# A change to a kernel

A Trainium2 kernel in raw Bass. Each change is traced through the code before it is run; then its result is given, and at the end why.

## The inputs

The reference program's inputs, by name, type and shape:

~~~text
x: float32 [8, 512, 256]
ctx_1024: float32 [8, 1601, 256]
L0_attn_Wq: float32 [256, 256]
L0_attn_bq: float32 [256]
L0_attn_Wk: float32 [256, 256]
L0_attn_bk: float32 [256]
L0_attn_Wv: float32 [256, 256]
L0_attn_bv: float32 [256]
L0_attn_Wo: float32 [256, 256]
L0_attn_bo: float32 [256]
L0_attn_rel_k: float32 [41, 16]
L0_attn_rel_v: float32 [41, 16]
L0_xattn_wq: float32 [256, 1024]
L0_xattn_wk: float32 [256, 1024]
L0_xattn_wv: float32 [256, 1024]
L0_xattn_wo: float32 [1024, 256]
L0_xattn_bo: float32 [256]
L0_xattn_w1: float32 [256, 1024]
L0_xattn_b1: float32 [1024]
L0_xattn_w2: float32 [1024, 256]
L0_xattn_b2: float32 [256]
L0_xattn_ln1_g: float32 [256]
L0_xattn_ln1_b: float32 [256]
L0_xattn_ln2_g: float32 [256]
L0_xattn_ln2_b: float32 [256]
L0_ffn_w_gate: float32 [704, 256]
L0_ffn_w_up: float32 [704, 256]
L0_ffn_w_down: float32 [256, 704]
~~~

## The kernel

This version passes the check below. Parts that the changes do not touch are left out, as marked.

~~~python
import numpy as np
NB, S, E, H, HD = 8, 512, 256, 16, 16
T = S // 128
MAX_REL = 20
VD = HD + 1
EV = H * VD
BAND = 2 * MAX_REL
NREL = BAND + 1
PAD = MAX_REL
ROW = PAD + S + PAD
WIN = 128 + BAND
FAR = 128 + MAX_REL
NFAR = S - FAR
WP = WIN + NFAR
# ... lines 15 to 24 left out
FF = 704
NFF = (FF + 127) // 128
FLAST = FF - (NFF - 1) * 128
QB = 16
EPS = 1e-5
HG = 4
NG = H // HG
GR = 88
NGR = FF // GR
BIG = 3.0e38
BINADE, TO_ROUND = 0x40800000, 0x0B400000
ROUND = 1.5 * 2.0 ** 22
UNDER = 2.0 ** -24 - 1.0
ARENA = 26976
HC = H // 2
TAB0 = HC * NREL + 5 * 4 * VD + EV + 2 * E
START_MEMSETS = 3
# ... lines 42 to 48 stand in the diff
MP = NM // PASSES
FIRST = -6
MBANKS = (2, 3, 4, 5)
LOADS = ((0, 1), (1, 4), (4, 8), (8, 12), (12, 13))
EQ = HG * 128
SLOTS_AT = {("band", 0): (-6, -5), ("band", 1): (-4,), ("band", 2): (-3,), ("band", 3): (-2,),
            ("wo", 0): (-1,), ("wo", 1): (0,), ("wo", 2): (1,), ("wo", 3): (2,), "ln": (3, 4, 5, 6),
            ("x", -1): (7, 8, 9), ("x", 0): (10, 11, 12), ("x", 1): (13, 14), ("x", 2): (15, 16), ("x", 3): (17, 18),
            "yn": (19, 20, 21), ("h", 1): (22,), ("h", 3): (23,), ("h", 5): (24,), ("h", 7): (25,)}
SLOTS_Q = (0, 0, 0, 1, 1, 1, 2, 2)
NORM_AT = 5
LOADS_K = ((0, 3), (3, 6), (6, 8))
OWN = {"dve_start": 60, "dve_prep": 8, "dve_norm": 2, "dve_scale": 1, "dve_attn": 8, "dve_tail": 63,
       "pool_tail": 4}
def build(nc, bass, mybir, d, out):
# ... lines 64 to 68 left out
    with ctx:
# ... lines 70 to 72 left out
        def sem(name, start=1):
            made = ctx.enter_context(nc.semaphore(name))
            starts.append((made, start))
            return made
# ... lines 77 to 90 left out
        wgT, wuT, wdT = sb("wgT", [128, 2, FF]), sb("wuT", [128, 2, FF]), sb("wdT", [128, NFF, E])
# ... lines 92 to 99 left out
        am, qsc, qrc = (sb(n, [128, 2, FF // QB]) for n in ("am", "qsc", "qrc"))
# ... lines 101 to 103 left out
        arena = sb("arena", [128, ARENA])
        used = [0]
        def carve(n, shape, at=None):
            lo = used[0] if at is None else at
            used[0] = lo + n
            assert used[0] <= ARENA, used[0]
            v = arena[:, lo:lo + n]
            if len(shape) == 2:
                return v.rearrange("p (a b) -> p a b", a=shape[0])
            if len(shape) == 3:
                return v.rearrange("p (a b c) -> p a b c", a=shape[0], b=shape[1])
            return v
# ... lines 116 to 118 left out
        vcur_at = used[0]
        Vcur = carve(T * EV, (T, H, VD))
        ot_at = used[0]
        OT = carve(T * 512, (T, 512))
        far_at = used[0]
        Kfar = carve(H * NFAR // 2, (H * NFAR // 2,)).bitcast(bf16).rearrange("p (h s) -> p h s", h=H)
        band_at = used[0]
        Pband = carve(T * H * BAND, (T, H, BAND))
        only_attn = band_at + T * H * NREL + T * H
        Wz = carve(NFAR + 2 * HG * WP, (NFAR + 2 * HG * WP,), only_attn)
        Wn = Wz[:, NFAR:].rearrange("p (j c) -> p j c", c=WP)
# ... lines 130 to 137 left out
        ctx_at = used[0]
# ... lines 139 to 143 left out
        qparts, kparts = (carve(PARTS * 512, (PARTS * 512,), PARTS * 512 * i).bitcast(bf16)
                          .rearrange("p (i c s) -> p i c s", i=PARTS, c=2) for i in range(2))
        xnT, xn = carve(1024, (2, 512)), carve(1024, (T, E))
        assert used[0] <= H * S // 2 + H * 64
        QT, KT = (carve(1024, (2, S), ot_at + 1024 * i) for i in range(2))
        assert used[0] <= far_at
# ... lines 150 to 157 left out
        hT = carve(4096, (NF, 512), far_at)
        yr = carve(1024, (T, E))
        assert used[0] <= only_attn
        zf = carve(1024, (T, E), vcur_at)
        xq = zf
        gs = carve(2 * FF, (2, FF), only_attn)
        xqT = carve(1024, (2, 512))
        qv, qe = (carve(2 * FF, (2, FF)) for _ in range(2))
# ... lines 166 to 179 stand in the diff
        qw = carve(2 * FF, (2, FF))
        rel0 = carve(TAB0, (TAB0,))
        PS = ctx.enter_context(nc.psum_tensor("PS", [128, 8 * 512], f32))
        def bank(i, lo=0, hi=512, parts=128):
            return PS[0:parts, i * 512 + lo:i * 512 + hi]
        bias_scr, prob_scr, q_scr, k_scr, far_scr = d["bias_scr"], d["prob_scr"], d["q_scr"], d["k_scr"], d["far_scr"]
        waits_alone = sem("waits_alone")
        consts_loaded = sem("consts_loaded")
# ... lines 188 to 220 left out
        vcur_ready = sem("vcur_ready")
# ... lines 222 to 225 left out
        eb_stored = [sem(f"eb_stored{g}") for g in range(NG)]
# ... lines 227 to 240 left out
        gt_psum = sem("gt_psum")
        gt_act = sem("gt_act")
        gt_dve = sem("gt_dve")
        kvt_psum = sem("kvt_psum")
        kvt_ready = sem("kvt_ready")
        m_psum = sem("m_psum")
        m_act = sem("m_act")
        part0_ready = sem("part0_ready")
# ... lines 249 to 254 stand in the diff
        scores_ready = sem("scores_ready")
        scores_biased = sem("scores_biased")
        margins_zero = sem("margins_zero")
        far_ready = sem("far_ready")
        far_part = sem("far_part")
        win_loaded = [sem("win_loaded0"), sem("win_loaded1")]
        probs_ready = sem("probs_ready")
        p_stored = [sem("p_stored0"), sem("p_stored1")]
# ... lines 263 to 301 left out
        quant_v = sem("quant_v")
# ... lines 303 to 306 left out
        xqT_psum = sem("xqT_psum")
        xqT_ready = sem("xqT_ready")
        gu_psum = sem("gu_psum")
        silu_ready = sem("silu_ready")
# ... lines 311 to 313 left out
        dn_psum = sem("dn_psum")
        out_ready = sem("out_ready")
        out_stored = sem("out_stored")
        class Steps:
# ... lines 318 to 324 left out
            def close(self):
                assert self.n == OWN[self.name], (self.name, self.n)
# ... lines 327 to 332 left out
        def norm_stats(eng, st, srcs, var, lo=0, have_stats=False):
            hi = lo + len(srcs)
            for i, x in zip(range(lo, hi), srcs):
# ... lines 336 to 339 left out
            for i in range(lo, hi):
                st(eng.bn_aggr(mv[:, i, :], bnst[:, i, :]))
            eng.wait_ge(st.sem, st.all())
            eng.tensor_scalar(rstd[:, lo:hi], mv[:, lo:hi, 1], EPS, None, ALU.add).then_inc(var, 1)
        def norm_apply(eng, srcs, outs, done, inv, turn, lo=0):
            eng.wait_ge(inv, turn + 1)
            for i, (x, y) in enumerate(zip(srcs, outs)):
                eng.tensor_scalar(y, x, mv[:, lo + i, 0:1], rstd[:, lo + i:lo + i + 1], ALU.subtract, ALU.mult).then_inc(done, 1)
# ... lines 348 to 364 left out
        def quant_divide(eng, X, p, parts, n):
            eng.tensor_tensor(qv[0:parts, p, 0:n].rearrange("p (b c) -> p b c", c=QB),
                              X.rearrange("p (b c) -> p b c", c=QB), bcast(qrc[0:parts, p, 0:n // QB], QB),
                              ALU.mult).then_inc(quant_v, 1)
        def quant_round(eng, st, p, parts, n, k):
            v, e, q = qv[0:parts, p, 0:n], qe[0:parts, p, 0:n], qc[0:parts, p, 0:n]
            eng.wait_ge(quant_v, k + 2)
            st(eng.tensor_scalar(e.bitcast(i32), v.bitcast(i32), BINADE, TO_ROUND, ALU.bitwise_and, ALU.bitwise_or))
            eng.wait_ge(st.sem, st.all())
            st(eng.scalar_tensor_tensor(v, e, ROUND, v, ALU.max, ALU.add))
# ... lines 375 to 381 left out
        wjobs = [("g", GR, 2 * E, i) for i in range(NGR // 2)] + [("u", GR, 2 * E, i) for i in range(NGR // 2)] \
            + [("d", 128, FF, i) for i in range(2)]
        NQ0 = len(wjobs)
        XQ = 2
        NXQ = T // XQ
        TROOTS = 3 + NXQ
        QPB = NXQ + T
# ... lines 389 to 403 left out
        def all_slots(slot, nb):
            for i in range(FIRST, CSTEPS):
                slot(nb, i)
# ... lines 407 to 413 left out
        def _(sp):
# ... lines 415 to 430 left out
            def load_ctx(nb):
                for k, (lo, hi) in enumerate(LOADS):
                    if hi < CT:
                        src = d["ctx"][ds(nb, 1), lo * 128:hi * 128, :].rearrange("o (k p) e -> p (o k) e", p=128)
                        sp.dma_start(cn[:, lo:hi, :], src).then_inc(ctx_loaded[k], 16)
                    else:
                        src = d["ctx"][ds(nb, 1), lo * 128:CTX, :].rearrange("o p e -> (o p) e")
                        sp.dma_start(cn[0:CLAST, lo, :], src).then_inc(ctx_loaded[k], 16)
# ... lines 439 to 442 left out
            def load_q(nb, t, g):
                sp.dma_start(Qp[:, g * HG:(g + 1) * HG, :],
                             q_scr[:, g * HG:(g + 1) * HG, t * 128:(t + 1) * 128]).then_inc(q_loaded[g], 16)
            def heads_out(dst, slot, c):
                return dst[slot * HD:(slot + 1) * HD, c * HC:(c + 1) * HC, :].rearrange("d h s -> h d s")
            def store_eb(nb, t, g):
                sp.wait_ge(eb_ready, NG * (T * nb + t) + g + 2)
                sp.sem_inc(waits_alone, 1)
                sp.dma_start(bias_scr[t, g * HG:(g + 1) * HG].rearrange("h (p r) -> p h r", r=SKEW)[:, :, BAND:BAND + 128],
                             Eb[:, eb_slot(t, g), :, :]).then_inc(eb_stored[g], 16)
            def load_window(nb, t, g):
                m = (nb * T + t) * NG + g
# ... lines 455 to 462 left out
            def first_window(nb, g, done):
                sp.wait_ge(bias_stored, 16 * T * (nb + 1) + 1)
                sp.sem_inc(waits_alone, 1)
                sp.wait_ge(done, NQ0 + nb * QPB + 1)
                sp.sem_inc(waits_alone, 1)
                load_window(nb, 0, g)
            def prepare(nb):
# ... lines 470 to 472 left out
                sp.sem_inc(waits_alone, 1)
                for i in range(PARTS):
                    for c in range(2):
                        sp.dma_start(heads_out(k_scr, i, c), kparts[:, i, c, :]).then_inc(parts_stored, 16)
                sp.wait_ge(far_ready, 3 * (nb + 1) + 1)
                sp.sem_inc(waits_alone, 1)
                sp.wait_ge(far_part, 2 * (nb + 1) + 1)
# ... lines 480 to 493 stand in the diff
                sp.sem_inc(waits_alone, 1)
                for lo, hi in LOADS_K:
# ... lines 496 to 511 stand in the diff
                    sp.sem_inc(waits_alone, 1)
                    sp.dma_start(prob_scr[t, g * HG:(g + 1) * HG, 0:128 * WIN].rearrange("h (p r) -> p h r", r=WIN),
                                 P[:, (g % 2) * HG:(g % 2 + 1) * HG, t * 128:t * 128 + WIN]).then_inc(p_stored[g % 2], 16)
                def load_band(t, g):
                    sp.wait_ge(p_stored[g % 2], 16 * ((b * T + t) * 2 + g // 2 + 1) + 1)
                    sp.sem_inc(waits_alone, 1)
                    sp.dma_start(Pband[:, t, g * HG:(g + 1) * HG, :],
                                 prob_scr[t, g * HG:(g + 1) * HG, :].rearrange("h (p r) -> p h r", r=SKEW)[:, :, 0:BAND]).then_inc(band_loaded[t], 16)
                def attn_tile(t, last):
                    for g in range(NG):
                        if g + 2 < NG:
                            load_window(b, t, g + 2)
                        elif not last:
                            load_window(b, t + 1, g + 2 - NG)
                        if not last:
# ... lines 527 to 529 left out
                            store_eb(b, t + 1, g)
# ... lines 531 to 533 left out
                    load_band(t, NG - 1)
                for t in range(T):
                    attn_tile(t, t == T - 1)
                sp.wait_ge(pv_done, T * NG * (b + 1) + 1)
                sp.sem_inc(waits_alone, 1)
                sp.wait_ge(mass_ready, T * NG * (b + 1) + 1)
# ... lines 540 to 544 left out
                prepare(b + 1)
                def store_out(t):
                    sp.wait_ge(out_ready, T * b + t + 2)
                    sp.sem_inc(waits_alone, 1)
                    sp.dma_start(out[ds(b, 1), t * 128:(t + 1) * 128, :].rearrange("o p e -> (o p) e"),
                                 yout[:, t, :]).then_inc(out_stored, 16)
                store_out(0)
                first_window(b + 1, 0, quant_v)
# ... lines 553 to 558 stand in the diff
            for k in range(2):
                sp.wait_ge(win_loaded[k], 16 * (T * 2 * NB + 1) + 1)
            for g in range(NG):
                sp.wait_ge(q_loaded[g], 16 * (T * NB + 1) + 1)
        @block.gpsimd
        def _(pool):
            pool.memset(mhalf[:], -0.5).then_inc(setup_pool, 1)
            pool.memset(zeros[:], 0.0).then_inc(setup_pool, 1)
            pool.memset(arena[:, 0:H * SKEW], 0.0).then_inc(setup_pool, 1)
            pool.wait_ge(consts_loaded, 16 * 11 + 1)
            for k, (kind, parts, n, i) in enumerate(wjobs):
# ... lines 570 to 574 left out
            def slot(nb, s):
# ... lines 576 to 582 left out
            def add_bo(nb):
                pool.wait_ge(xn_ready, T * (nb + 1) + 1)
                pool.sem_inc(waits_alone, 1)
                pool.tensor_tensor(xin[:], xin[:], rows[:, V_BO:V_BO + 1, :].broadcast_to([128, T, E]), ALU.add)\
                    .then_inc(xb_ready, 1)
            def far_edge(nb, t, g):
                if t == 0 and g == 0:
                    pool.wait_ge(r_act, 2 * T * (nb + 1) + 1)
                    pool.sem_inc(waits_alone, 1)
                if t:
                    pool.wait_ge(eb_stored[(g + 2) % NG], 16 * (T * nb + t + (1 if g >= 2 else 0)) + 1)
                    pool.sem_inc(waits_alone, 1)
                pool.tensor_tensor(Eb[:, eb_slot(t, g), :, :], tail_mask[:].unsqueeze(1).broadcast_to([128, HG, 128]),
                                   bcast(Rb[:, t, g * HG:(g + 1) * HG, BAND], 128), ALU.mult).then_inc(eb_ready, 1)
            def key_rest(nb):
                pool.wait_ge(far_ready, 3 * nb + 2)
                pool.sem_inc(waits_alone, 1)
                pool.wait_ge(part0_ready, 2 * nb + 2)
                pool.sem_inc(waits_alone, 1)
                pool.tensor_tensor(Krest[:], KT[:], kparts[:, 0], ALU.subtract).then_inc(rest_ready, 1)
            def far_rest(nb):
                pool.wait_ge(far_part, 2 * nb + 2)
                pool.sem_inc(waits_alone, 1)
                pool.tensor_tensor(KfarT, KfarT, farparts[0], ALU.subtract).then_inc(far_ready, 1)
            def query_rest(nb):
                pool.wait_ge(part0_ready, 2 * nb + 3)
                pool.sem_inc(waits_alone, 1)
                pool.tensor_tensor(Qrest, QT[:], qparts[:, 0], ALU.subtract).then_inc(rest_ready, 1)
            def last_part(nb, i):
                parts, rest = ((kparts, Krest), (qparts, Qrest))[i]
                pool.wait_ge(part1_ready, 2 * nb + i + 2)
                pool.sem_inc(waits_alone, 1)
                pool.tensor_tensor(parts[:, 2], rest, parts[:, 1], ALU.subtract).then_inc(part2_ready, 1)
            def last_far(nb):
                pool.wait_ge(far_part, 2 * nb + 3)
                pool.sem_inc(waits_alone, 1)
                pool.wait_ge(m2_psum, T * nb + 1)
                pool.sem_inc(waits_alone, 1)
                pool.tensor_tensor(farparts[2], KfarT, farparts[1], ALU.subtract).then_inc(far_ready, 1)
            def margins(g):
# ... lines 623 to 629 stand in the diff
                pool.wait_ge(v_ready, 2 * (nb + 1) + 1)
                pool.sem_inc(waits_alone, 1)
                pool.memset(Vcur[:, :, :, HD:VD].rearrange("p t h o -> p (t h) o"), 1.0).then_inc(vcur_ready, 1)
                pool.tensor_copy(Vcur[:, 0, :, 0:HD], V[:, 0, :].rearrange("p (h d) -> p h d", d=HD)).then_inc(vcur_ready, 1)
                for t in range(1, T):
                    pool.tensor_tensor(Vcur[:, t, :, 0:HD], V[:, t, :].rearrange("p (h d) -> p h d", d=HD),
                                       rows[:, V_EDGE, :].rearrange("p (h d) -> p h d", d=HD), ALU.add).then_inc(vcur_ready, 1)
            all_slots(slot, 0)
            root(pool, rstd[:, 0:T], x_var, x_rstd, 1)
            add_bo(0)
            key_rest(0)
            far_rest(0)
            last_part(0, 0)
            last_far(0)
            query_rest(0)
            last_part(0, 1)
            for g in range(NG):
                far_edge(0, 0, g)
# ... lines 648 to 662 stand in the diff
                    pool.sem_inc(waits_alone, 1)
                    pool.tensor_tensor(prod[:], P[:, (g % 2) * HG:(g % 2 + 1) * HG, t * 128 + BAND:t * 128 + BAND + 128],
                                       mass_mask[:].unsqueeze(1).broadcast_to([128, HG, 128]), ALU.mult).then_inc(mass_mul, 1)
                for t in range(T):
                    for g in range(NG):
                        if t + 1 < T:
                            far_edge(b, t + 1, g)
                        edge_mass(t, g)
# ... lines 671 to 680 left out
                for t in range(T):
                    pool.wait_ge(qx_ready, T * b + t + 2)
                    pool.sem_inc(waits_alone, 1)
                    pool.tensor_tensor(yr[:, t, :], Qx[:, t, :], rows[:, V_XBO, :], ALU.add).then_inc(y_res, 1)
# ... lines 685 to 689 left out
                for t in range(T):
                    pool.wait_ge(y_ready, T * b + t + 2)
                    pool.sem_inc(waits_alone, 1)
                    st(pool.tensor_tensor(yr[:, t, :], y[:, t, :], rows[:, V_XB2, :], ALU.add))
                    pool.wait_ge(st.sem, st.all())
                    pool.sem_inc(waits_alone, 1)
                    pool.tensor_tensor(yr[:, t, :], yr[:, t, :], xin[:, t, :], ALU.add).then_inc(y2_res, 1)
# ... lines 697 to 701 left out
                def finish_xq(i):
                    quant_finish(pool, xq[:, XQ * i:XQ * (i + 1), :].rearrange("p a b -> p (a b)"), i % 2, 128, XQ * E,
                                 NQ0 + b * QPB + i)
                def divide(t):
                    pool.wait_ge(quant_s, T * b + t + 2)
                    pool.sem_inc(waits_alone, 1)
                    quant_divide(pool, gs[:, t % 2, :], t % 2, 128, FF)
                def finish(t):
                    quant_finish(pool, qc[:, t % 2, :], t % 2, 128, FF, NQ0 + b * QPB + NXQ + t)
# ... lines 711 to 719 left out
                query_rest(b + 1)
                divide(0)
                last_part(b + 1, 1)
                finish_xq(1)
                divide(1)
                finish(0)
                divide(2)
                far_edge(b + 1, 0, 0)
# ... lines 728 to 747 stand in the diff
            def evac_g(nb, p):
                act.wait_ge(cg_done, cstep(nb, (p + 1) * CT - 1))
                act.activation(Gs[:, p * MP:p * MP + 2, :].rearrange("p a b -> p (a b)"), bank(4), ACT.Copy).then_inc(g_act, 1)
            def slot(nb, s):
                j = s + 3
                if 0 <= j < CSTEPS:
                    n = crows(j % CT)
                    act.wait_ge(ck_psum, cstep(nb, j))
# ... lines 756 to 787 left out
            def key_part0(nb):
                act.wait_ge(kT_ready, 2 * (nb + 1) + 1)
                act.activation(kparts[:, 0], KT[:], ACT.Copy).then_inc(part0_ready, 1)
            def far_part0(nb):
                act.wait_ge(far_ready, 3 * nb + 2)
                act.activation(farparts[0], KfarT, ACT.Copy).then_inc(far_part, 1)
# ... lines 794 to 796 left out
            def far_part1(nb):
                act.wait_ge(far_ready, 3 * nb + 3)
                act.activation(farparts[1], KfarT, ACT.Copy).then_inc(far_part, 1)
# ... lines 800 to 803 left out
            def query_part0(nb):
                act.wait_ge(qT_ready, 2 * (nb + 1) + 1)
                act.activation(qparts[:, 0], QT[:], ACT.Copy).then_inc(part0_ready, 1)
            def query_part1(nb):
                act.wait_ge(rest_ready, 2 * nb + 3)
                act.activation(qparts[:, 1], Qrest, ACT.Copy).then_inc(part1_ready, 1)
# ... lines 810 to 819 left out
            def store_band(nb, t):
                act.wait_ge(r_act, 2 * (T * nb + t + 1) + 1)
                act.dma_start(bias_scr[t].rearrange("h (p r) -> p h r", r=SKEW)[:, :, 0:BAND],
                              Rb[:, t, :, 0:BAND]).then_inc(bias_stored, 16)
            all_slots(slot, 0)
# ... lines 825 to 836 left out
            query_part1(0)
            for t in range(T):
                copy_r(0, t)
            for t in range(T):
                store_band(0, t)
            with act.Fori(0, NB) as b:
                def slots(at):
                    for s in SLOTS_AT[at]:
                        slot(b + 1, s)
                def exps(t, h):
                    g, j = divmod(h, HG)
                    tile = b * T + t
                    u, m = tile * H + h, tile * NG + g
# ... lines 850 to 858 left out
                def evac(t, h):
                    m, j = (b * T + t) * NG + h // HG, h % HG
# ... lines 861 to 863 left out
                def attn_act(t, last):
                    for h in range(H):
# ... lines 866 to 869 left out
                        if t == 0 and h == HG - 1:
                            act.wait_ge(out_stored, 16 * T * b + 1)
                        if h % HG != DVE_EVAC:
                            evac(t, h)
                    act.wait_ge(pv_done, (b * T + t + 1) * NG + 1)
                    if t >= 2:
                        act.wait_ge(eb_stored[t], 16 * T * (b + 1) + 1)
                    if not last:
                        act.activation(Vcur[:, t + 1, :, 0:HD], V[:, t + 1, :].rearrange("p (h d) -> p h d", d=HD), ACT.Copy)\
# ... lines 879 to 919 left out
                    act.wait_ge(h_psum, NF * b + f + 2)
                    act.activation(hT[:, f, :], bank(f % 4), ACT.Gelu, bias=cols[:, 4 + f:5 + f]).then_inc(h_ready, 1)
                    if f % 2:
                        slots(("h", f))
                evac_g(b + 1, 1)
                def copy_xq(i):
                    act.wait_ge(xqT_psum, NXQ * b + i + 2)
                    act.activation(xqT[:, :, XQ * i * 128:XQ * (i + 1) * 128],
# ... lines 928 to 939 stand in the diff
                    act.activation(hqT[:, t % 2, 4, :], bank(7, 0, 128), ACT.Copy).then_inc(ht_ready, 1)
                    act.activation(hqT[0:FLAST, t % 2, 5, :], bank(7, 128, 256, FLAST), ACT.Copy).then_inc(ht_ready, 1)
                copy_xn(b + 1)
                copy_key(b + 1)
                copy_gt(b + 1)
                key_part0(b + 1)
                far_part0(b + 1)
                key_part1(b + 1)
                far_part1(b + 1)
                copy_m(b + 1)
                copy_query(b + 1)
# ... lines 951 to 971 stand in the diff
        @block.vector
        def _(dve):
            st = Steps(dve_start, "dve_start")
            dve.wait_ge(consts_loaded, 16 * 11 + 1)
            dve.sem_inc(waits_alone, 1)
            dve.tensor_tensor(cols[:, C_FAR:C_FAR + 1], cols[:, C_FAR:C_FAR + 1], cols[:, C_FAR + 1:C_FAR + 2], ALU.subtract)\
                .then_inc(tables_ready, 1)
            o = HC * NREL
# ... lines 980 to 986 left out
            dve.tensor_tensor(rows[:, V_BV, :], rows[:, V_BV, :], rel0[:, o + EV:o + EV + E], ALU.add).then_inc(tables_ready, 1)
# ... lines 988 to 1000 left out
            for k, (kind, parts, n, i) in enumerate(wjobs):
# ... lines 1002 to 1024 left out
            def slot(nb, s):
                i = s - FIRST
                if i < CT:
                    n, p = crows(i), i % 2
                    st = Steps(dve_norm, "dve_norm", nb * CT + i)
                    k = [k for k, (lo, hi) in enumerate(LOADS) if lo <= i < hi][0]
# ... lines 1031 to 1036 left out
                    dve.tensor_scalar(crs[0:n, p:p + 1], cmv[0:n, p, 1:2], EPS, None, ALU.add).then_inc(c_var, 1)
                    st.close()
                j = s + 2
                if 0 <= j < CSTEPS:
# ... lines 1041 to 1043 left out
                    st(dve.tensor_reduce(css[0:n, j % 2, :], csq[0:n, j % 2, :].rearrange("p (h c) -> p h c", c=XD), AX.X, ALU.add))
# ... lines 1045 to 1048 left out
                if 0 <= i < CT:
# ... lines 1050 to 1057 left out
                    dve.scalar_tensor_tensor(x, x, crs[0:n, p:p + 1], rows[0:n, V_B1, :], ALU.mult, ALU.add)\
# ... lines 1059 to 1074 left out
                    dve.tensor_tensor(KVT[:, 4 * j:4 * j + 4, :], bank(4 + j).rearrange("p (a b) -> p a b", a=4),
                                      pair_mask[:].unsqueeze(1).broadcast_to([128, 4, 128]), ALU.mult).then_inc(kvt_ready, 1)
            def far_keys(nb):
                dve.wait_ge(kT_ready, 2 * (nb + 1) + 1)
                dve.tensor_scalar(KfarT, KT[:, :, FAR:S], cols[:, C_FAR:C_FAR + 1], None, ALU.add).then_inc(far_ready, 1)
            all_slots(slot, 0)
            evac_g(0, 1)
            norm_x(0)
# ... lines 1083 to 1089 stand in the diff
                def bias(t, h):
                    g, j = divmod(h, HG)
                    tile = b * T + t
                    u = tile * H + h
                    at = NFAR + ((g % 2) * HG + j) * WP + PAD - t * 128
                    if j == 0:
                        dve.wait_ge(win_loaded[g % 2], 16 * (tile * 2 + g // 2 + 1) + 1)
                    dve.wait_ge(scores_ready, u + 2)
                    dve.sem_inc(waits_alone, 1)
                    dve.tensor_tensor_reduce(out=bank(j), in0=bank(j), in1=Wz[:, at:at + S], scale=-0.25, scalar=BIG,
                                             op0=ALU.add, op1=ALU.min, accum_out=nmax[:, j:j + 1]).then_inc(scores_biased, 1)
                def evac(t, h):
                    m, j = (b * T + t) * NG + h // HG, h % HG
# ... lines 1103 to 1105 left out
                def edge_sum(t, g):
                    m = (b * T + t) * NG + g
                    dve.wait_ge(mass_mul, m + 2)
                    dve.tensor_reduce(mass[:, t, g * HG:(g + 1) * HG], prod, AX.X, ALU.add).then_inc(mass_ready, 1)
# ... lines 1110 to 1132 left out
                def combine(t):
                    dve.wait_ge(f_psum, T * b + t + 2)
                    summed = bank(2 + t % 2, 0, EV).rearrange("p (h c) -> p h c", c=VD)
                    st(dve.reciprocal(rl[:, t, :], summed[:, :, HD]))
                    dve.wait_ge(st.sem, st.all())
                    st(dve.tensor_tensor(Oraw[:, t, :].rearrange("p (h c) -> p h c", c=HD), summed[:, :, 0:HD], bcast(rl[:, t, :], HD),
                                         ALU.mult))
                    dve.wait_ge(st.sem, st.all())
                    dve.tensor_tensor(Oraw[:, t, :], Oraw[:, t, :], rows[:, V_BV, :], ALU.add).then_inc(attn_ready, 1)
# ... lines 1142 to 1148 left out
                for t in range(T):
                    dve.wait_ge(wo_psum, T * b + t + 2)
                    dve.wait_ge(xb_ready, b + 2)
                    dve.tensor_tensor(xin[:, t, :], xin[:, t, :], bank(2 + t % 2, 0, E), ALU.add).then_inc(x1_ready, 1)
# ... lines 1153 to 1163 left out
                dve.tensor_scalar(rstd[:, 0:T], mv[:, 0:T, 1], EPS, None, ALU.add).then_inc(t_var, 1)
# ... lines 1165 to 1168 left out
                dve.tensor_scalar(rstd2[:], mv[:, 0:T, 1], EPS, None, ALU.add).then_inc(t_var, 1)
# ... lines 1170 to 1180 left out
                dve.tensor_scalar(QnT[:, 1, :], bank(1), cols[:, C_G1 + 1:C_G1 + 2], cols[:, C_B1 + 1:C_B1 + 2], ALU.mult, ALU.add).then_inc(qnT_ready, 1)
                def sum_q(t):
                    p = t % 2
                    dve.wait_ge(sq_ready, T * b + t + 2)
                    st(dve.tensor_reduce(ss[:, p, :], sq.rearrange("p (h c) -> p h c", c=XD), AX.X, ALU.add))
# ... lines 1186 to 1198 left out
                for t in range(T):
# ... lines 1200 to 1210 left out
                    dve.tensor_tensor(y[:, t, :], yr[:, t, :], bank(7, 256, 512), ALU.add).then_inc(y_ready, 1)
# ... lines 1212 to 1218 left out
                dve.tensor_scalar(rstd[:, 0:T], mv[:, 0:T, 1], EPS, None, ALU.add).then_inc(t_var, 1)
# ... lines 1220 to 1225 left out
                dve.tensor_scalar(ynT[:, 1, :], bank(3), cols[:, C_G2 + 1:C_G2 + 2], cols[:, C_B2 + 1:C_B2 + 2], ALU.mult, ALU.add).then_inc(ynT_ready, 1)
# ... lines 1227 to 1230 left out
                def add_x2(t):
                    dve.wait_ge(m2_psum, T * b + t + 2)
                    dve.wait_ge(y2_res, T * b + t + 2)
                    dve.tensor_tensor(x2[:, t, :], yr[:, t, :], bank(t % 2, 0, E), ALU.add).then_inc(x2_ready, 1)
                def stats_x2(i):
                    dve.wait_ge(x2_ready, T * b + XQ * (i + 1) + 1)
                    norm_stats(dve, st, [x2[:, t, :] for t in range(XQ * i, XQ * (i + 1))], t_var, XQ * i)
                def scale_xq(i):
                    some = range(XQ * i, XQ * (i + 1))
                    norm_apply(dve, [x2[:, t, :] for t in some], [zf[:, t, :] for t in some], zf_ready, t_rstd,
                               TROOTS * b + 4 + i, XQ * i)
                    dve.wait_ge(zf_ready, T * b + XQ * (i + 1) + 1)
                    quant_scale(dve, st, zf[:, XQ * i:XQ * (i + 1), :].rearrange("p a b -> p (a b)"), i % 2, 128, XQ * E,
                                NQ0 + b * QPB + i)
                def count_xq(i):
                    quant_round(dve, st, i, 128, XQ * E, NQ0 + b * QPB + i)
                def gate_h(t):
                    g0 = (t % 2) * 3 * 512
                    dve.wait_ge(silu_ready, T * b + t + 2)
                    dve.tensor_tensor(gs[:, t % 2, :], gs[:, t % 2, :], PS[:, g0 + FF:g0 + 2 * FF], ALU.mult).then_inc(hh_ready, 1)
                    dve.wait_ge(hh_ready, T * b + t + 2)
                    quant_scale(dve, st, gs[:, t % 2, :], t % 2, 128, FF, NQ0 + b * QPB + NXQ + t, divide=False)
                def count_h(t):
# ... lines 1254 to 1262 stand in the diff
                stats_x2(0)
                copy_gt(b + 1)
                far_keys(b + 1)
                scale_xq(0)
                add_x2(2)
                mask_kv(b + 1)
                count_xq(0)
                add_x2(3)
                stats_x2(1)
                scale_xq(1)
                gate_h(0)
                count_xq(1)
                gate_h(1)
                count_h(0)
                gate_h(2)
# ... lines 1278 to 1289 stand in the diff
                return pe.matmul(o, l, r, start=start, stop=stop, **kw)
            def tr(o, i):
                return pe.transpose(o, i, ident[0:i.shape[0], 0:i.shape[0]])
            pe.wait_ge(consts_loaded, 16 * 11 + 1)
            pe.sem_inc(waits_alone, 1)
            for k, (kind, parts, n, i) in enumerate(wjobs):
                pe.wait_ge(quant_out, 2 + k + 2)
                if k:
                    pe.wait_ge(qwT_ready, 2 * k + 1)
                if kind == "d":
                    for c in range(NFF):
                        w = min(128, FF - c * 128)
# ... lines 1302 to 1307 left out
            pe.wait_ge(qwT_ready, 2 * NQ0 + 1)
# ... lines 1309 to 1313 left out
            def slot(nb, s):
# ... lines 1315 to 1401 left out
            all_slots(slot, 0)
# ... lines 1403 to 1407 left out
            project_query(0)
            project_v(0)
            for t in range(T):
                relative(0, t)
            with pe.Fori(0, NB) as b:
                def slots(at):
                    for s in SLOTS_AT[at]:
                        slot(b + 1, s)
# ... lines 1416 to 1423 stand in the diff
                    u = (b * T + t) * H + h
                    near = min(t * 128 + FAR, S)
                    if j == 0:
                        pe.wait_ge(q_loaded[g], 16 * (b * T + t + 1) + 1)
                    if t or g:
                        pe.wait_ge(probs_ready, u - HG + 2)
                    i = mm(bank(j, 0, near), Qp[:, h, :], Kp[:, h, 0:near], True, True)
                    if near < S:
                        i = mm(bank(j, near, S), Qp[:, h, :], Kfar[:, h, near - FAR:NFAR], True, True)
                    i.then_inc(scores_ready, 1)
                def transpose_probs(t, h):
                    tile = b * T + t
                    g, j = divmod(h, HG)
                    m = tile * NG + g
                    pe.wait_ge(probs_ready, tile * H + h + 2)
                    if j == 3:
                        pe.wait_ge(pt_copied[1], m + 2)
                    else:
                        pe.wait_ge(pt_copied[0], 3 * m + (0, 2, 1)[j] - 2 + 3)
                    for k in range(T):
                        i = tr(bank(TBANKS[j], k * 128, (k + 1) * 128),
                               P[:, g % 2 * HG + j, PAD + k * 128:PAD + (k + 1) * 128])
                    i.then_inc(transposed, 1)
                def weigh(t, g):
# ... lines 1448 to 1453 stand in the diff
                    for k in range(T):
                        for j in range(HG):
                            h = g * HG + j
                            i = mm(PS[32 * j:32 * j + VD, 6 * 512 + g * 128:6 * 512 + (g + 1) * 128],
                                   Vcur[:, k, h, :], PTs[:, j, k * 128:(k + 1) * 128],
                                   g == 0 and k == 0, True, skip_group_check=True)
                    i.then_inc(pv_done, 1)
                def attn_pe(t, last):
                    for g in range(NG):
# ... lines 1463 to 1471 left out
                    weigh(t, NG - 1)
# ... lines 1473 to 1478 left out
                def transpose_band(t):
                    pe.wait_ge(fa_act, T * b + t + 1)
                    pe.wait_ge(fa_dve, 2 * (T * b + t) + 1)
                    pe.wait_ge(band_loaded[t], 16 * NG * (b + 1) + 1)
                    pe.wait_ge(mass_ready, (T * b + t + 1) * NG + 1)
# ... lines 1484 to 1489 left out
                def weigh_band(t):
# ... lines 1491 to 1496 left out
                    for g in range(NG):
# ... lines 1498 to 1584 left out
                def transpose_xq(i):
                    pe.wait_ge(quant_out, 2 + NQ0 + b * QPB + i + 2)
# ... lines 1587 to 1593 left out
                    ins.then_inc(xqT_psum, 1)
                def gate_up(t):
                    if t == 0:
                        pe.wait_ge(x2_ready, T * (b + 1) + 1)
                    if t == 1:
                        pe.wait_ge(v_ready, 2 * (b + 2) + 1)
                    if t >= 2:
                        pe.wait_ge(hh_ready, T * b + t)
                    pe.wait_ge(xqT_ready, NXQ * b + t // XQ + 2)
                    g0 = (t % 2) * 3 * 512
                    for w, o, lo, hi in ((wgT, 0, 0, 512), (wgT, 0, 512, FF), (wuT, FF, 0, 1024 - FF), (wuT, FF, 1024 - FF, FF)):
                        for c in range(2):
                            i = mm(PS[:, g0 + o + lo:g0 + o + hi], xqT[:, c, t * 128:(t + 1) * 128], w[:, c, lo:hi], c == 0, c == 1)
                    i.then_inc(gu_psum, 1)
                def down(t):
                    pe.wait_ge(quant_out, 2 + NQ0 + b * QPB + NXQ + t + 2)
                    if t == 0:
                        pe.wait_ge(r_act, 2 * T * (b + 2) + 1)
                    for c in range(NFF):
                        w = min(128, FF - c * 128)
                        i = tr(bank(6 + c // 4, (c % 4) * 128, (c % 4 + 1) * 128, w), qc[:, t % 2, c * 128:c * 128 + w])
                    i.then_inc(ht_psum, 1)
                    pe.wait_ge(ht_ready, 3 * (T * b + t + 1) + 1)
                    if t == 0:
                        pe.wait_ge(hh_ready, T * b + 4)
                    if t >= 2:
                        pe.wait_ge(out_ready, T * b + t)
                    for c in range(NFF):
                        w = min(128, FF - c * 128)
                        i = mm(bank(t % 2, 0, E), hqT[0:w, t % 2, c, :], wdT[0:w, c, :], c == 0, c == NFF - 1)
                    i.then_inc(dn_psum, 1)
# ... lines 1625 to 1632 left out
                context_out(b + 1)
                project_query(b + 1)
                transpose_xq(0)
                gate_up(0)
                project_v(b + 1)
                relative(b + 1, 0)
                gate_up(1)
                relative(b + 1, 1)
# ... lines 1641 to 1650 stand in the diff
    f = np.float32
    def halves(w):
        return np.ascontiguousarray(w.reshape(-1, 128, w.shape[1]).transpose(1, 0, 2))
    d = {"x": np.concatenate([a["x"], np.zeros((1, S, E), f)]), "ctx": np.concatenate([a["ctx_1024"], np.zeros((1, CTX, E), f)])}
    d["wq"], d["wk"] = halves(a["L0_attn_Wq"].T), halves(a["L0_attn_Wk"].T)
    d["wv"], d["wo"] = halves(a["L0_attn_Wv"].T), halves(a["L0_attn_Wo"].T)
    d["cwq"], d["cwk"], d["cwv"] = (halves(a["L0_xattn_" + n]) for n in ("wq", "wk", "wv"))
    d["cwo"], d["w1"], d["w2"] = (halves(a["L0_xattn_" + n]) for n in ("wo", "w1", "w2"))
# ... lines 1659 to 1665 left out
    d["cols"] = np.concatenate([a["L0_attn_bq"].reshape(2, 128).T, a["L0_attn_bk"].reshape(2, 128).T,
                                a["L0_xattn_b1"].reshape(8, 128).T]
                               + [a["L0_xattn_" + n].reshape(2, 128).T for n in ("ln1_g", "ln1_b", "ln2_g", "ln2_b")]
                               + [np.tile(rk[r], 128 // HD)[:, None] for r in (BAND, 0)], axis=1)
    def tables(kt, vt):
        bk = np.zeros((128, HC, NREL), f)
        for j in range(HC):
            bk[j * HD:(j + 1) * HD, j, :] = kt.T
        bv = np.zeros((H, BAND, H, VD), f)
        br = np.zeros((H, H, VD), f)
        for h in range(H):
            bv[h, :, h, 0:HD] = vt[0:BAND]
            br[h, h, 0:HD] = vt[BAND]
# ... lines 1679 to 1700 left out
def kernel(**inputs):
# ... lines 1702 to 1710 left out
    d["q_scr"] = nc.dram_tensor("q_scr", [len(SLOTS_Q) * HD, H, S], mybir.dt.bfloat16, kind="Internal").ap()
    d["k_scr"] = nc.dram_tensor("k_scr", [PARTS * HD, H, S], mybir.dt.bfloat16, kind="Internal").ap()
    d["far_scr"] = nc.dram_tensor("far_scr", [PARTS * HD, H, NFAR], mybir.dt.bfloat16, kind="Internal").ap()
    out = nc.dram_tensor("out", [NB, S, E], mybir.dt.float32, kind="ExternalOutput").ap()
# ... lines 1715 to 1717 left out
~~~

## The check

Each version is built for the chip and then run in the instruction-level simulator with its race detector on. The run must end, and the outputs must be finite and agree with the reference within bounds. A version can fail by a data race, a semaphore race, a deadlock, NaN or inf, wrong values, a read of memory that it has not written, or a refusal by the build. The simulator fills memory that was never written with NaN and refuses most reads of bytes that still belong to an earlier tile. The race detector takes semaphore waits and drains, with what follows from them, as order. Queue order serves between TensorE's matmuls and transposes, except in the row-tile case below; on another engine it does not order a compute instruction's write after an earlier compute instruction's read, whatever the distance. It also counts as data races, when nothing orders them, two engines on one PSUM bank and 32-partition quadrant, reads included; two matmuls from different row tiles of one tiling mode into one bank and quadrant; and two Pool instructions in which different Q7 cores both read or both write the same 16 partitions, the cores being counted from each operand's start partition. A wait on an engine's compute instruction covers its earlier compute instructions. Most reads of SBUF or PSUM bytes last written under another tensor's name are refused, padding included.

## Change 1, to the kernel above

~~~diff
--- before.py
+++ after.py
@@ -42,7 +42,7 @@
 PARTS = 3
 TBANKS = (4, 5, 7, 5)
 DVE_EVAC = 1
-STORES = 4 * PARTS + 16
+STORES = 2 * PARTS + 16
 PASSES = 2
 CSTEPS = PASSES * CT
 HALF = INNER // PASSES
@@ -166,14 +166,14 @@
         gt_at = used[0]
         used[0] += 2 * 2 * FF
         qc = carve(2 * FF, (2, FF))
-        hq_at = used[0]
         hqT = carve(2 * NFF * 128, (2, NFF, 128))
         x2 = carve(1024, (T, E))
         yout = x2
         GT = [carve(1024, (NM, 128), gt_at), xn.rearrange("p t e -> p (t e)").rearrange("p (m c) -> p m c", c=128)]
-        KfarT = carve(2 * NFAR, (2, NFAR), hq_at)
+        KfarT = carve(2 * NFAR, (2, NFAR), gt_at + 1024)
         farparts = [carve(NFAR, (NFAR,), at).bitcast(bf16).rearrange("p (c s) -> p c s", c=2)
                     for at in (used[0], used[0] + NFAR, far_at)]
+        assert 1024 + 4 * NFAR <= 4 * FF
         raw_wg = carve(NGR * E, (NGR, E), H * SKEW)
         raw_wu = carve(NGR * E, (NGR, E))
         raw_wd = carve(2 * FF, (2, FF))
@@ -249,6 +249,7 @@
         rest_ready = sem("rest_ready")
         part1_ready = sem("part1_ready")
         part2_ready = sem("part2_ready")
+        far_stored = sem("far_stored")
         parts_stored = sem("parts_stored")
         k_loaded = sem("k_loaded")
         q_loaded = [sem(f"q_loaded{g}") for g in range(NG)]
@@ -480,14 +481,25 @@
                 sp.sem_inc(waits_alone, 1)
                 for i in range(PARTS):
                     for c in range(2):
-                        sp.dma_start(heads_out(far_scr, i, c), farparts[i][:, c, :]).then_inc(parts_stored, 16)
+                        sp.dma_start(heads_out(far_scr, i, c), farparts[i][:, c, :]).then_inc(far_stored, 16)
+                def store_q(part):
+                    for slot in range(len(SLOTS_Q)):
+                        if SLOTS_Q[slot] == part:
+                            for c in range(2):
+                                sp.dma_start(heads_out(q_scr, slot, c), qparts[:, part, c, :]).then_inc(parts_stored, 16)
+                sp.wait_ge(part0_ready, 2 * (nb + 1) + 1)
+                sp.sem_inc(waits_alone, 1)
+                store_q(0)
+                sp.wait_ge(far_stored, 16 * 2 * PARTS * (nb + 1) + 1)
+                sp.sem_inc(waits_alone, 1)
+                for lo, hi in LOADS_K:
+                    sp.dma_start(Kfar[lo * HD:hi * HD, :, :], far_scr[0:(hi - lo) * HD]).then_inc(k_loaded, 16)
                 sp.wait_ge(part1_ready, 2 * (nb + 1) + 1)
                 sp.sem_inc(waits_alone, 1)
+                store_q(1)
                 sp.wait_ge(part2_ready, 2 * (nb + 1) + 1)
                 sp.sem_inc(waits_alone, 1)
-                for slot, part in enumerate(SLOTS_Q):
-                    for c in range(2):
-                        sp.dma_start(heads_out(q_scr, slot, c), qparts[:, part, c, :]).then_inc(parts_stored, 16)
+                store_q(2)
                 sp.wait_ge(parts_stored, 16 * STORES * (nb + 1) + 1)
                 sp.sem_inc(waits_alone, 1)
                 sp.wait_ge(v_psum, 2 * (nb + 1) + 1)
@@ -496,16 +508,16 @@
                     sp.dma_start(Kp[lo * HD:hi * HD, :, :], k_scr[0:(hi - lo) * HD]).then_inc(k_loaded, 16)
                 for g in range(NG):
                     load_q(nb, 0, g)
-                for lo, hi in LOADS_K:
-                    sp.dma_start(Kfar[lo * HD:hi * HD, :, :], far_scr[0:(hi - lo) * HD]).then_inc(k_loaded, 16)
-                for g in range(NG):
-                    store_eb(nb, 0, g)
+                store_eb(nb, 0, 0)
+                store_eb(nb, 0, 1)
             sp.wait_ge(qwT_ready, 2 * NQ0 + 1)
             sp.dma_start(xin[:], d["x"][0].rearrange("(t p) e -> p t e", p=128)).then_inc(x_loaded, 16)
             load_ctx(0)
             prepare(0)
             first_window(0, 0, quant_v)
             first_window(0, 1, quant_c)
+            store_eb(0, 0, 2)
+            store_eb(0, 0, 3)
             with sp.Fori(0, NB) as b:
                 def store_probs(t, g):
                     sp.wait_ge(probs_ready, (b * T + t) * H + (g + 1) * HG + 1)
@@ -553,6 +565,8 @@
                 store_out(1)
                 store_out(2)
                 first_window(b + 1, 1, quant_c)
+                store_eb(b + 1, 0, 2)
+                store_eb(b + 1, 0, 3)
                 store_out(3)
             sp.wait_ge(out_stored, 16 * T * NB + 1)
             sp.wait_ge(k_loaded, 16 * 2 * len(LOADS_K) * (NB + 1) + 1)
@@ -623,7 +637,9 @@
                 if g == 0:
                     pool.memset(Wz[:, 0:NFAR], 0.0).then_inc(margins_zero, 1)
                 pool.memset(Wn[:, g * HG:(g + 1) * HG, WIN:WP], 0.0).then_inc(margins_zero, 1)
-            def pads():
+            def pads(nb):
+                pool.wait_ge(far_stored, 16 * 2 * PARTS * (nb + 1) + 1)
+                pool.sem_inc(waits_alone, 1)
                 pool.memset(P[:, :, 0:PAD], 0.0).then_inc(setup_pool, 1)
                 pool.memset(P[:, :, PAD + S:ROW], 0.0).then_inc(setup_pool, 1)
             def values(nb):
@@ -648,15 +664,16 @@
             values(0)
             margins(0)
             margins(1)
-            pads()
+            pads(0)
             with pool.Fori(0, NB) as b:
                 def slots(at):
                     for s in SLOTS_AT[at]:
                         slot(b + 1, s)
-                pool.wait_ge(out_stored, 16 * T * b + 1)
-                pool.sem_inc(waits_alone, 1)
                 def edge_mass(t, g):
                     m = (b * T + t) * NG + g
+                    if t == 0 and g == 0:
+                        pool.wait_ge(out_stored, 16 * T * b + 1)
+                        pool.sem_inc(waits_alone, 1)
                     pool.wait_ge(probs_ready, (m + 1) * HG + 1)
                     pool.sem_inc(waits_alone, 1)
                     pool.wait_ge(mass_ready, m + 1)
@@ -728,20 +745,20 @@
                 far_edge(b + 1, 0, 1)
                 finish(1)
                 divide(3)
-                far_edge(b + 1, 0, 2)
-                far_edge(b + 1, 0, 3)
-                pool.wait_ge(xqT_psum, NXQ * (b + 1) + 1)
-                pool.sem_inc(waits_alone, 1)
-                values(b + 1)
                 finish(2)
                 pool.wait_ge(quant_v, NQ0 + (b + 1) * QPB + 1)
                 pool.sem_inc(waits_alone, 1)
                 margins(0)
                 finish(3)
                 margins(1)
+                far_edge(b + 1, 0, 2)
+                far_edge(b + 1, 0, 3)
                 pool.wait_ge(ht_psum, T * (b + 1) + 1)
                 pool.sem_inc(waits_alone, 1)
-                pads()
+                pads(b + 1)
+                pool.wait_ge(xqT_psum, NXQ * (b + 1) + 1)
+                pool.sem_inc(waits_alone, 1)
+                values(b + 1)
                 st.close()
         @block.scalar
         def _(act):
@@ -928,12 +945,12 @@
                                    bank(3 * (i + 1)).rearrange("p (c t) -> p c t", c=2), ACT.Copy).then_inc(xqT_ready, 1)
                 def silu(t):
                     act.wait_ge(gu_psum, T * b + t + 2)
+                    if t >= 2:
+                        act.wait_ge(quant_v, NQ0 + b * QPB + NXQ + t)
                     g0 = (t % 2) * 3 * 512
                     act.activation(gs[:, t % 2, :], PS[:, g0:g0 + FF], ACT.Silu).then_inc(silu_ready, 1)
                 def copy_hq(t):
                     act.wait_ge(ht_psum, T * b + t + 2)
-                    if t == 0:
-                        act.wait_ge(parts_stored, 16 * STORES * (b + 2) + 1)
                     if t >= 2:
                         act.wait_ge(dn_psum, T * b + t - 1 + 1)
                     act.activation(hqT[:, t % 2, 0:4, :].rearrange("p a b -> p (a b)"), bank(6), ACT.Copy).then_inc(ht_ready, 1)
@@ -951,21 +968,21 @@
                 copy_xq(0)
                 query_part0(b + 1)
                 silu(0)
+                query_part1(b + 1)
                 copy_v(b + 1)
                 copy_r(b + 1, 0)
-                query_part1(b + 1)
+                silu(1)
                 store_band(b + 1, 0)
-                silu(1)
                 copy_r(b + 1, 1)
                 copy_xq(1)
+                silu(2)
                 store_band(b + 1, 1)
-                silu(2)
                 copy_r(b + 1, 2)
+                silu(3)
+                store_band(b + 1, 2)
                 copy_r(b + 1, 3)
-                store_band(b + 1, 2)
+                copy_hq(0)
                 store_band(b + 1, 3)
-                copy_hq(0)
-                silu(3)
                 copy_hq(1)
                 copy_hq(2)
                 copy_hq(3)
@@ -1083,7 +1100,10 @@
             copy_gt(0)
             far_keys(0)
             mask_kv(0)
-            with dve.Fori(0, NB) as b:
+            def add_out(b, t):
+                dve.wait_ge(dn_psum, T * b + t + 2)
+                dve.tensor_tensor(yout[:, t, :], x2[:, t, :], bank(t % 2, 0, E), ALU.add).then_inc(out_ready, 1)
+            def batch(b):
                 def slots(at):
                     for s in SLOTS_AT[at]:
                         slot(b + 1, s)
@@ -1254,9 +1274,6 @@
                     if t >= 2:
                         dve.wait_ge(ht_psum, T * b + t)
                     quant_round(dve, st, t % 2, 128, FF, NQ0 + b * QPB + NXQ + t)
-                def add_out(t):
-                    dve.wait_ge(dn_psum, T * b + t + 2)
-                    dve.tensor_tensor(yout[:, t, :], x2[:, t, :], bank(t % 2, 0, E), ALU.add).then_inc(out_ready, 1)
                 evac_g(b + 1, 1)
                 add_x2(0)
                 add_x2(1)
@@ -1278,12 +1295,17 @@
                 count_h(1)
                 gate_h(3)
                 count_h(2)
-                add_out(0)
                 count_h(3)
-                add_out(1)
-                add_out(2)
-                add_out(3)
+                add_out(b, 0)
+                add_out(b, 1)
                 st.close()
+            batch(0)
+            with dve.Fori(0, NB - 1) as b:
+                add_out(b, 2)
+                add_out(b, 3)
+                batch(b + 1)
+            add_out(NB - 1, 2)
+            add_out(NB - 1, 3)
         @block.tensor
         def _(pe):
             def mm(o, l, r, start, stop, **kw):
@@ -1416,8 +1438,6 @@
                 pe.wait_ge(out_ready, T * b + 1)
                 pe.sem_inc(waits_alone, 1)
                 pe.wait_ge(r_act, 2 * T * (b + 1) + 1)
-                pe.wait_ge(vcur_ready, (T + 1) * (b + 1) + 1)
-                pe.sem_inc(waits_alone, 1)
                 pe.wait_ge(k_loaded, 16 * 2 * len(LOADS_K) * (b + 1) + 1)
                 def scores(t, h):
                     g, j = divmod(h, HG)
@@ -1448,6 +1468,9 @@
                     tile = b * T + t
                     pe.wait_ge(pt_copied[0], 3 * (tile * NG + g + 1) + 3)
                     pe.wait_ge(pt_copied[1], tile * NG + g + 2)
+                    if t == 0 and g == 0:
+                        pe.wait_ge(vcur_ready, (T + 1) * (b + 1) + 1)
+                        pe.sem_inc(waits_alone, 1)
                     if g == 0:
                         pe.wait_ge(o_evac, tile + 1)
                         pe.wait_ge(vcur_moved, b * (T - 1) + t + 1)
@@ -1641,10 +1664,9 @@
                 transpose_xq(1)
                 gate_up(2)
                 relative(b + 1, 2)
+                gate_up(3)
                 relative(b + 1, 3)
-                down(0)
-                gate_up(3)
-                for t in range(1, T):
+                for t in range(T):
                     down(t)
 def _arrange(inputs):
     a = {k: np.asarray(v) for k, v in inputs.items()}
~~~

### Trace

1. Hunks in order.
- STORES 28 → 22 (parts_stored).
- KfarT and farparts[0..1] move from hq_at to gt_at + 1024, with a size assert.
- New semaphore far_stored.
- prepare: far stores count on far_stored; q stores split by part; the Kfar load moves up; store_eb 2 and 3 move after first_window(…, 1, …).
- pads(nb) waits far_stored.
- Pool's out_stored wait moves into edge_mass(0, 0).
- Pool tail: far_edge 2 and 3 and values(b+1) move later.
- ACT: silu gains a quant_v wait; copy_hq(0) loses its parts_stored wait; the tail is reordered.
- DVE: batch() is unrolled once; add_out 2 and 3 move past the trip edge.
- PE: the vcur_ready wait moves to weigh(0, 0); gate_up(3) moves before relative(3) and down(0).

2. Counts. parts_stored gets 3·2 key stores plus 8·2 query stores, 22, which equals `2 * PARTS + 16`. far_stored gets 6 per batch, matching `16 * 2 * PARTS * (nb + 1) + 1`. SLOTS_Q has three 0s, three 1s and two 2s, so store_q(0..2) covers all eight slots. k_loaded still gets 3 + 3 loads per batch, and its printed waits ask for all six. No wait takes a partial count while two transfers share the semaphore.

3. Space. NFAR = 512 − 148 = 364. KfarT is 728 words and each farpart is 364 words. 1024 + 728 + 364 + 364 = 2480 ≤ 2816, so they end inside the reserved `used[0] += 2 * 2 * FF` gap, clear of GT[0] (first 1024 words) and qc. The cursor after farparts[2] is reset by `raw_wg = carve(…, H * SKEW)`, so raw_wg, raw_wu, raw_wd, qw and rel0 do not move.

4. Who else owns the gap? Attention buffers above only_attn share it; Wz takes 364 + 8·532 = 4620 words, and the carve of P is left out. pads now waits far_stored, which covers the DMA reads of farparts, and through far_ready all KfarT arithmetic. P's bulk writes by ACT follow scores, and PE waits k_loaded, whose Kfar loads were issued after the far_stored wait. The opposite direction: far_keys(b+1) runs after copy_gt(b+1), which already writes neighbouring bytes once the attention phase is over. ctx buffers that might lie here are left out.

5. Does dropping `act.wait_ge(parts_stored, …)` expose hqT? It guarded the old KfarT at hq_at. hqT now shares no bytes with KfarT or the farparts, so that reason is gone. Later ACT writes over Kp or P sit behind PE's k_loaded wait, and the Kp loads follow SP's parts_stored wait.

6. Early Kfar load. Kfar covers far_at to far_at + 2912, overlapping farparts[2] and hT. farparts[2] is read by the far stores, closed by the far_stored wait. hT is read by the m2 matmuls; last_far waits `m2_psum, T * nb + 1`, and SP waits far_ready 3(nb+1)+1, which includes last_far. Could Qrest lie in these bytes? It is read after this load can start; its carve is in the omitted lines. Nothing printed puts it there.

7. Early q stores. store_q(0) follows part0_ready 2(nb+1)+1, the query part's increment; key is 2nb+2 and query 2nb+3. The q_scr bytes were read by the previous batch's load_q, whose q_loaded PE waited on before its scores, far ahead of project_query. That order holds.

8. silu. gs[t%2] is reused at t = 2. divide(0) is job k = NQ0 + 6b + 2 and leaves quant_v at k + 2 = NQ0 + 6b + 4. The wait is NQ0 + 6b + 2 + 2, the same. For t = 3 it is divide(1). DVE's two xq divides come before, since divide(0) waits quant_s after gate_h(0). No foreign increment can meet it early.

9. Cycle test in the tail.
- silu(2) needs divide(0), behind query_rest, which needs query_part0: earlier on ACT.
- last_part(b+1, 1) needs query_part1, now earlier on ACT.
- silu(3) needs divide(1), behind finish_xq(1), then gate_h(1), then silu(1).
- gate_up(3) needs hh_ready 4b+3, gate_h(1).
- copy_r 3 follows silu(3), and PE issues gate_up(3) before relative(3).
- down(0) waits all r_act, then ACT's copy_hq(0). Pool's far_edge 0 waits r_act after divide(2) and finish(0), so down(0) has its quant_out.
- count_h(2) needs down(0)'s transposes; finish(3) needs down(1)'s. down(2) and down(3) need add_out 0 and 1, which end batch().
Everything advances.

10. PSUM. gate_up(3) writes banks 3 to 5 after hh_ready shows silu(1) and gate_h(1) finished reading them. down(0) writes bank 0 after hh_ready 4b+4, gate_h(2); down(1) uses bank 1 of the same group. Banks 6 and 7 wait for r_act. relative's own waits are left out, but gate_up(2) waits for copy_xq(1), so bank 6 is free before relative(2).

11. DVE trips. batch(0); then b = 0 does add_out(0, 2), add_out(0, 3), batch(1); b = 6 does add_out(6, …), batch(7); then add_out(7, 2..3). Every out_ready increment happens once, in order. PE's next `out_ready, T * b + 1` is met before the scores, and SP's store_out(3) likewise. add_out uses no Steps counter, so the OWN counts stay.

12. vcur_ready. values(b+1) writes Vcur after the xqT_psum wait, so xq in the same bytes is finished. First reader: weigh(0, 0) has the wait; ACT's Vcur copy, a write, waits pv_done. The waits at pads and values are on far_stored, ht_psum, xqT_psum and v_ready, all from the previous tail.

13. Pool out_stored move. Only far_edge(b, 1, 0) now precedes the wait. It waits eb_stored[2] ≥ 16(4b+1)+1, the store of (b, 0, 2), which SP issues before store_out(3), so no cycle. Its waits follow a two-step reuse, suggesting bytes tail far_edges already write beside yout. eb_slot is left out. prod is still behind the wait.

14. pads readers. store_probs reads P's margins after probs_ready; the wait linking setup_pool to it is in omitted lines. The pads increments keep count and order.

15. SP order. store_eb 2 needs far_edge 2 after margins(1); first_window 1 precedes it on SP. margins waits quant_v and finish(3), none of which needs SP's later work.

16. Forecast: no printed line yields a fault. The riskiest new access is the early Kfar load over hT and farparts[2], closed by `far_stored` and last_far's m2_psum wait; the unseen placement of Qrest is the residual risk and would show as a data race. A pass is expected.

Verdict before the run: it passes the check (chance of passing: 70 in 100).

### Result

The version passed the check. It also gave the right result on a Trainium2 chip.

## Why change 1 passed

A near version failed with a data race:

~~~text
RaceCondition: Single-core race (core 0)
WRITE(arena) without proper synchronization with prior op READ(arena) which is Pool instruction #179, but this WRITE is only synchronized with Pool instructions through #178.
Prior Instruction I-1845 :  PL TensorTensor out=[dt.float32@arena_set+18016:[[26976, 128], [1, 704]]] in=[dt.float32@arena_set+15584:[[26976, 128], [1, 704]], dt.float32@qrc_set+44:[[88, 128], [1, 44], [0, 16]]] op=AluOpType.mult  update:S[quant_v]++1
[cut]
~~~

From that version to this one:

~~~diff
--- before.py
+++ after.py
@@ -946,4 +946,6 @@
                 def silu(t):
                     act.wait_ge(gu_psum, T * b + t + 2)
+                    if t >= 2:
+                        act.wait_ge(quant_v, NQ0 + b * QPB + NXQ + t)
                     g0 = (t % 2) * 3 * 512
                     act.activation(gs[:, t % 2, :], PS[:, g0:g0 + FF], ACT.Silu).then_inc(silu_ready, 1)
~~~

The easiest place to break was the reuse of `gs[:, t % 2, :]` by `silu(3)`. Pool's `divide(1)` reads slot 1, and ACT overwrites it two tiles later.

Before the change, ACT ran `copy_hq(0)` before `silu(3)`. Its `ht_psum` wait followed `down(0)`, which waited on `quant_out` from `finish(0)`, issued by Pool after `divide(1)`. On PE, `gate_up(3)` also stood after `down(0)`. Both links go with this change: `silu(3)` and `gate_up(3)` now come first. In the printed code the latest Pool work that the remaining waits reach is `finish_xq(1)`, just before `divide(1)`: `copy_xq(1)` waits on `xqT_psum`, whose transposes wait on its `quant_out`, and `gate_up(3)` waits on `xqT_ready`.

The near version's message fits. The prior read is a Pool multiply incrementing `quant_v`, 704 wide, with `qrc_set+44`, so p = 1 (FF // QB = 44). Order reached #178, the read is #179. The writer is cut from the message, but the repair changes only `silu`, and the next write of slot 1 after `divide(1)` is `silu(3)`.

The added `act.wait_ge(quant_v, NQ0 + b * QPB + NXQ + t)` closes it. For t = 3 it asks for NQ0 + 6b + 5, the value `divide(1)` (k = NQ0 + 6b + 3) leaves at k + 2. `silu(2)` was already covered, since `finish_xq(1)` follows `divide(0)` on Pool.

The deciding rule is the check's: a compute instruction's write needs a semaphore path from another engine's earlier read, and a wait on an engine's compute instruction covers, of that engine's compute instructions, only that one and earlier ones.

The trace in hindsight. The forecast was right. Step 8 decided it: it matched the new wait to the `quant_v` value of `divide(0)` and `divide(1)`. It did not say that the wait became necessary because `silu(3)` and `gate_up(3)` left their places behind `copy_hq(0)` and `down(0)`. Step 16 named the early Kfar load as the riskiest access; the near run shows the `gs` reuse breaking without its line, while a failure at the Kfar load is not run. Steps 4, 6, 13 and 14 left doubts on unprinted lines (the carves of P and Qrest, `eb_slot`, the setup_pool wait); the pass settles them for the simulator, and the correct chip result shows no harm there in that run.

To carry over. When a write to a two-slot buffer moves ahead of another wait on its engine, or its producer moves likewise, trace whether that wait was what ordered it after the slot's last reader, and compare the exact instruction the remaining waits reach with that reader.
